# Finer-grained handoffs between normalisation, hologram products, router transposes and logits, with a reordered Vector-engine schedule

A Trainium2 kernel in raw Bass, reviewed for correctness before it was run.

## The reference

~~~python
import numpy as np
import jax
import jax.numpy as jnp
def _softmax(x, axis=-1):
    return jax.nn.softmax(x, axis=axis)
def _gelu(x):
    return jax.nn.gelu(x, approximate=True)
def _silu(x):
    return jax.nn.silu(x)
def _sigmoid(x):
    return jax.nn.sigmoid(x)
def _layernorm(x, axis=-1, eps=1e-05):
    m = jnp.mean(x, axis=axis, keepdims=True)
    v = jnp.var(x, axis=axis, keepdims=True)
    return (x - m) / jnp.sqrt(v + eps)
def _scatter_add(tgt, idx, src, axis=0):
    return tgt.at[idx].add(src)
def _segment_sum(src, seg, n):
    return jax.ops.segment_sum(src, seg, n)
kernel_name = 'mk_sandwich_d1_jaxref_r8_41a33e'
def setup_inputs(seed: int=0):
    np.random.seed(seed)
    _w = jnp.asarray
    def _L0_attn_setup():
        import jax, jax.numpy as jnp
        import numpy as np
        DIM = 128
        def _circ_conv(x, key):
            D = x.shape[-1]
            return jnp.fft.irfft(jnp.fft.rfft(x, axis=-1) * jnp.fft.rfft(key), n=D, axis=-1)
        def _circ_corr(x, key):
            D = x.shape[-1]
            return jnp.fft.irfft(jnp.fft.rfft(x, axis=-1) * jnp.conj(jnp.fft.rfft(key)), n=D, axis=-1)
        key = jax.random.key(seed)
        k0, k1, k2 = jax.random.split(key, 3)
        B, T, D = (4, 256, DIM)
        x = jax.random.normal(k0, (B, T, D), dtype=jnp.float32)
        bind_key = jax.random.normal(k1, (D,), dtype=jnp.float32) * 0.02
        unbind_key = jax.random.normal(k2, (D,), dtype=jnp.float32) * 0.02
        gate = jnp.ones((1,), dtype=jnp.float32)
        decay = jnp.asarray(0.9, dtype=jnp.float32)
        return {'x': x, 'bind_key': bind_key, 'unbind_key': unbind_key, 'gate': gate, 'decay': decay}
    _L0_attn_in = _L0_attn_setup()
    def _L0_ffn_setup():
        import jax, jax.numpy as jnp
        import numpy as np
        S, B, H, F, E, K = (256, 4, 128, 512, 8, 2)
        key = jax.random.key(seed)
        k1, k2, k3, k4 = jax.random.split(key, 4)
        scale_h = 1.0 / np.sqrt(H)
        scale_f = 1.0 / np.sqrt(F)
        return {'x': jax.random.normal(k1, (S, B, H), dtype=jnp.float32), 'router_w': jax.random.normal(k2, (H, E), dtype=jnp.float32) * scale_h, 'w1': jax.random.normal(k3, (E, H, F), dtype=jnp.float32) * scale_h, 'w2': jax.random.normal(k4, (E, F, H), dtype=jnp.float32) * scale_f}
    _L0_ffn_in = _L0_ffn_setup()
    _d = {'L0_attn_x': _L0_attn_in['x'], 'L0_attn_bind_key': _L0_attn_in['bind_key'], 'L0_attn_unbind_key': _L0_attn_in['unbind_key'], 'L0_attn_gate': _L0_attn_in['gate'], 'L0_attn_decay': _L0_attn_in['decay'], 'L0_ffn_router_w': _L0_ffn_in['router_w'], 'L0_ffn_w1': _L0_ffn_in['w1'], 'L0_ffn_w2': _L0_ffn_in['w2']}
    _x0 = _d['L0_attn_x']
    _d['L0_attn_x'] = jax.random.normal(jax.random.fold_in(jax.random.key(seed), 1), (4, 512, 128), dtype=_x0.dtype)
    del _x0
    return _d
def reference(L0_attn_x, L0_attn_bind_key, L0_attn_unbind_key, L0_attn_gate, L0_attn_decay, L0_ffn_router_w, L0_ffn_w1, L0_ffn_w2):
    def _L0_attn_ref(x, bind_key, unbind_key, gate, decay):
        import jax, jax.numpy as jnp
        import numpy as np
        DIM = 128
        def _circ_conv(x, key):
            D = x.shape[-1]
            return jnp.fft.irfft(jnp.fft.rfft(x, axis=-1) * jnp.fft.rfft(key), n=D, axis=-1)
        def _circ_corr(x, key):
            D = x.shape[-1]
            return jnp.fft.irfft(jnp.fft.rfft(x, axis=-1) * jnp.conj(jnp.fft.rfft(key)), n=D, axis=-1)
        B, T, D = x.shape
        bound = _circ_conv(x, bind_key)
        d = jax.nn.sigmoid(decay)
        pos = jnp.arange(T, dtype=x.dtype)
        diff = pos[:, None] - pos[None, :]
        causal = diff >= 0
        decay_matrix = jnp.where(causal, d ** jnp.maximum(diff, 0.0), 0.0)
        hologram = jnp.einsum('ts,bsd->btd', decay_matrix, bound)
        retrieved = _circ_corr(hologram, unbind_key)
        return x + gate * retrieved
    def _L0_ffn_ref(x, router_w, w1, w2):
        import jax, jax.numpy as jnp
        import numpy as np
        S, B, H, F, E, K = (256, 4, 128, 512, 8, 2)
        s, b, h = x.shape
        xt = x.reshape(-1, h)
        logits = xt @ router_w
        probs = jax.nn.softmax(logits, axis=-1)
        top_p, top_i = jax.lax.top_k(probs, K)
        out = jnp.zeros_like(xt)
        for e in range(E):
            gate_e = jnp.sum(jnp.where(top_i == e, top_p, 0.0), axis=-1)
            hidden = jax.nn.gelu(xt @ w1[e], approximate=True)
            out = out + gate_e[:, None] * (hidden @ w2[e])
        return out.reshape(s, b, h)
    x = L0_attn_x
    x = x + _layernorm(_L0_attn_ref(_layernorm(x, axis=-1), L0_attn_bind_key, L0_attn_unbind_key, L0_attn_gate, L0_attn_decay), axis=-1)
    x = x + _layernorm(_L0_ffn_ref(_layernorm(x, axis=-1), L0_ffn_router_w, L0_ffn_w1, L0_ffn_w2), axis=-1)
    return x
_drawn_inputs = setup_inputs
def setup_inputs(seed=0):
    import zlib
    import numpy as np
    out = dict(_drawn_inputs(seed))
    spreads = {}
    factors = {}
    for name, (base, spread) in spreads.items():
        noise = np.random.default_rng([zlib.crc32(name.encode()), seed]).standard_normal(out[name].shape)
        drawn = base * np.exp(spread * noise) if base else spread * noise
        out[name] = jnp.asarray(drawn.astype(out[name].dtype))
    for name, factor in factors.items():
        out[name] = (out[name] * factor).astype(out[name].dtype)
    return out
~~~

## The kernel before

This version passed the check below.

Parts that the change does not touch are left out, as marked.

~~~python
from contextlib import ExitStack
import concourse.bass as bass
from concourse import mybir
P = 128
D = 128
SEQS, SEQ = 4, 512
TOKENS = SEQS * SEQ
TILES = TOKENS // P
CHUNKS = SEQ // P
E, F, K = 8, 512, 2
FC = F // P
EPS = 1e-5
WARMING = 14
LOWEST = -3e38
ROOT_GUESS = 0x5f3759df
REGION = TOKENS + P
FULL_BLOCKS = K * TOKENS // P
BLOCKS = (K * TOKENS + E * (P - 1)) // P
EARLY_SEQS = 2
EARLY = -(-(K * EARLY_SEQS * SEQ - E * (P - 1)) // P)
LATE = BLOCKS - EARLY
SPARE = BLOCKS - FULL_BLOCKS
ROW = D + 2
ADDR, GATE = D, D + 1
RING = 10
ROUNDS = BLOCKS // RING
REST = BLOCKS - ROUNDS * RING
# ... lines 28 to 30 left out
ALU = mybir.AluOpType
ACT = mybir.ActivationFunctionType
AX = mybir.AxisListType
def build(nc, x_in, keys_in, scalars_in, router_in, w1_in, w2_in, out, slots, returned):
    ctx = ExitStack()
    with ctx:
        def sb(name, shape, dt=F32):
            return ctx.enter_context(nc.sbuf_tensor(name, shape, dt))
        def sem(name):
            return ctx.enter_context(nc.semaphore(name))
# ... lines 41 to 44 left out
        x1 = sb("x1", [P, TILES, D])
        holo_t = sb("holo_t", [P, SEQS, SEQ])
        n3_t = sb("n3_t", [P, SEQS, SEQ])
        rows = sb("rows", [P, TILES, K, ROW])
        n3 = rows[:, :, 0, 0:D]
        slot_of = sb("slot_of", [P, TILES, K], I32)
        w1 = sb("w1", [P, E, F])
        w2 = sb("w2", [P, E, FC, D])
        router = sb("router", [P, E])
        ident = sb("ident", [P, P])
        below = sb("below", [P, P], BF16)
        ones = sb("ones", [P, P], BF16)
# ... lines 57 to 66 left out
        toep = [sb(f"toep{i}", [P, 3 * P]) for i in range(2)]
        decay_m = sb("decay_m", [P, SEQ])
        st = [sb(f"st{n}", [P, TILES, 6]) for n in range(4)]
        mv = [sb(f"mv{n}", [P, TILES, 2]) for n in range(4)]
# ... lines 71 to 74 left out
        ROOTS = ((3, 1), (2, 2), (3, 2))
# ... lines 76 to 120 left out
        bank = [ctx.enter_context(nc.psum_tensor(f"bank{i}", [P, 512], F32)) for i in range(8)]
        holo_ps, ret_ps, n3t_ps = bank[0:2], bank[2:4], bank[4:6]
        logit_ps = bank[6][:, 0:CHUNKS * E].rearrange("p (u e) -> p u e", e=E)
        mix_ps = bank[7][:, 0:P]
# ... lines 125 to 144 left out
        mix_mm = sem("mix_mm")
        mix_done = sem("mix_done")
        stats_done = [sem(f"stats_done{i}") for i in range(4)]
        aggr_done = [sem(f"aggr_done{i}") for i in range(4)]
        eps_added = [sem(f"eps_added{i}") for i in range(4)]
        rstd_done = [sem(f"rstd_done{i}") for i in range(4)]
        shift_done = [sem(f"shift_done{i}") for i in range(4)]
        root_step = [sem(f"root_step{i}") for i in range(len(ROOTS))]
        late_shift_done = sem("late_shift_done")
        n1_first = sem("n1_first")
        n1_done = sem("n1_done")
        holo_mm = sem("holo_mm")
        holo_out = sem("holo_out")
        ret_mm = sem("ret_mm")
        mixed_done = sem("mixed_done")
        normed_done = sem("normed_done")
        x1_done = sem("x1_done")
        n3_first = sem("n3_first")
        n3_done = sem("n3_done")
        n3t_mm = sem("n3t_mm")
        n3t_out = sem("n3t_out")
        rows_copied = sem("rows_copied")
        logits_mm = sem("logits_mm")
        logits_out = sem("logits_out")
        ldif_done = sem("ldif_done")
        exp_done = sem("exp_done")
        picks_done = sem("picks_done")
        rank_mm = sem("rank_mm")
        router_step = sem("router_step")
        slots_done = sem("slots_done")
        gates_done = sem("gates_done")
        dispatched = [sem(f"dispatched{i}") for i in range(2)]
        pads_ready = sem("pads_ready")
        spare_padded = sem("spare_padded")
        padded = sem("padded")
        pad_rows_done = sem("pad_rows_done")
        table_step = sem("table_step")
        early_table_done = sem("early_table_done")
        table_done = sem("table_done")
        xg_loaded = [sem(f"xg_loaded{i}") for i in range(RING)]
        xgt_mm = sem("xgt_mm")
        xgt_out = sem("xgt_out")
        w1_ready = sem("w1_ready")
        up_mm = sem("up_mm")
        gelu_done = sem("gelu_done")
        down_mm = sem("down_mm")
        y_done = sem("y_done")
        sends = sem("sends")
        y_sent = [sem(f"y_sent{i}") for i in range(RING)]
        yk_loaded = [sem(f"yk_loaded{i}") for i in range(SEQS)]
        ff_done = sem("ff_done")
        fn_done = sem("fn_done")
        ff_normed = sem("ff_normed")
        fo_done = sem("fo_done")
        stored = sem("stored")
        block = ctx.enter_context(nc.Block())
        x_tiles = x_in.rearrange("s (c p) d -> s p c d", p=P)
        out_tiles = out.rearrange("s (c p) d -> s p c d", p=P)
        def of_seq(s):
            return slice(CHUNKS * s, CHUNKS * (s + 1))
        def tiles_of(s):
            return range(CHUNKS * s, CHUNKS * (s + 1))
        PAIR = 2
        def wait_normed(engine, first, done, s):
            if s == 0:
                engine.wait_ge(first, CHUNKS)
            else:
                engine.wait_ge(done, CHUNKS * s)
        @block.sync
        def _(sp):
            sp.dma_start(scalars[:], scalars_in).then_inc(scalars_loaded, 16)
            for s in range(SEQS):
                sp.dma_start(x[:, of_seq(s), :], x_tiles[s]).then_inc(x_loaded[s], 16)
            sp.dma_start(router[:], router_in).then_inc(router_loaded, 16)
            sp.wait_ge(pads_ready, 2)
            sp.dma_start(slots[E * REGION:E * REGION + SPARE * P, :].rearrange("(b p) c -> p b c", p=P),
                         pads[:, E:, :]).then_inc(spare_padded, 16)
            def load_block(r, j):
                i = j if r is None else r * RING + j
                row = sp.value_load(block_row[0:1, bass.ds(i, 1)], min_val=0,
                                    max_val=E * REGION + (SPARE - 1) * P)
                if r is not None:
                    sp.wait_ge(y_sent[j], r * 16)
                sp.dma_start(xg[j][:], slots[bass.ds(row, P), :]).then_inc(xg_loaded[j], 16)
            sp.wait_ge(early_table_done, 2)
            sp.wait_ge(dispatched[0], 16 * EARLY_SEQS * CHUNKS * K)
            for j in range(EARLY):
                load_block(None, j)
            sp.wait_ge(pad_rows_done, 1)
            for e in range(E):
                first = sp.value_load(pad_row[0:1, e:e + 1], min_val=0, max_val=E * REGION - P)
                sp.dma_start(slots[bass.ds(first, P), :], pads[:, e, :]).then_inc(padded, 16)
            sp.wait_ge(table_done, 2)
            sp.wait_ge(spare_padded, 16)
            sp.wait_ge(padded, 16 * E)
            sp.wait_ge(dispatched[1], 16 * (SEQS - EARLY_SEQS) * CHUNKS * K)
            for j in range(EARLY, RING):
                load_block(None, j)
            with sp.Fori(1, ROUNDS) as r:
                for j in range(RING):
                    load_block(r, j)
            for j in range(REST):
                load_block(ROUNDS, j)
            for j in range(RING):
                sp.wait_ge(y_sent[j], 16 * (ROUNDS + (j < REST)))
            back = returned[0:K * TOKENS, :].rearrange("(s c p k) d -> s p c (k d)", c=CHUNKS, p=P, k=K)
            for s in range(SEQS):
                sp.dma_start(yk[:, of_seq(s), :], back[s]).then_inc(yk_loaded[s], 16)
            for s in range(SEQS):
                sp.wait_ge(fo_done, s + 1)
                sp.dma_start(out_tiles[s], normed[:, of_seq(s), :]).then_inc(stored, 16)
            sp.wait_ge(stored, 16 * SEQS)
        @block.gpsimd
        def _(pool):
            pool.memset(toep[0][:], 0.0).then_inc(zeroed, 1)
            pool.wait_ge(zeroed, 1)
            pool.affine_select(out=toep[0][:, P:], in_=toep[0][:, P:], compare_op=ALU.not_equal, fill=1.0, base=0,
                               pattern=[[-1, 2 * P]], channel_multiplier=1).then_inc(toep_start, 1)
            pool.memset(toep[1][:, 0:P], 0.0).then_inc(toep_start, 1)
            pool.memset(below[:], 1.0).then_inc(router_consts, 1)
            pool.memset(ones[:], 1.0).then_inc(router_consts, 1)
            pool.wait_ge(router_consts, 2)
            pool.affine_select(out=below[:], in_=below[:], compare_op=ALU.is_gt, fill=0.0, base=0,
                               pattern=[[1, P]], channel_multiplier=-1).then_inc(router_consts, 1)
            pool.iota(prefer[:], pattern=[[0, CHUNKS], [-1, E]], base=E, channel_multiplier=0,
                      allow_small_or_imprecise_dtypes=True).then_inc(router_consts, 1)
            pool.iota(region_row[:], pattern=[[REGION, E]], base=0, channel_multiplier=0,
                      allow_small_or_imprecise_dtypes=True).then_inc(router_consts, 1)
            pool.memset(count[:], 0.0).then_inc(router_consts, 1)
            pool.iota(rows[:, :, :, ADDR].bitcast(I32), pattern=[[K * P, TILES], [1, K]], base=0,
                      channel_multiplier=K).then_inc(router_consts, 1)
            pool.memset(minus_half[:], -0.5).then_inc(half_done, 1)
            pool.memset(ident[:], 0.0).then_inc(ident_done, 1)
            pool.wait_ge(ident_done, 1)
            pool.affine_select(out=ident[:], in_=ident[:], compare_op=ALU.not_equal, fill=1.0, base=0,
                               pattern=[[-1, P]], channel_multiplier=1).then_inc(ident_done, 1)
            pool.wait_ge(sig, 3)
# ... lines 282 to 287 left out
            shifts = [0] * 4
            def one_over_std(s, n, with_shift):
                t = of_seq(s)
                shifts[n] += with_shift
# ... lines 292 to 307 left out
                for c, k in lots:
                    t = CHUNKS * s + c
                    pool.indirect_dma_start(
                        out=slots, out_offset=bass.IndirectOffsetOnAxis(ap=slot_of[:, t, k:k + 1], axis=0),
                        in_=rows[:, t, k, :], in_offset=None).then_inc(dispatched[s >= EARLY_SEQS], 16)
            lots = [(c, k) for c in range(CHUNKS) for k in range(K)]
            one_over_std(0, 0, False)
            for s in range(1, SEQS):
                one_over_std(s, 0, True)
            one_over_std(0, 1, False)
            pool.memset(pads[:], 0.0).then_inc(pads_ready, 1)
            one_over_std(0, 2, False)
            one_over_std(1, 1, False)
            pool.wait_ge(pads_ready, 1)
            pool.iota(pads[:, :, ADDR].bitcast(I32), pattern=[[P, E + SPARE]], base=K * TOKENS,
                      channel_multiplier=1).then_inc(pads_ready, 1)
            pool.iota(step_no[:], pattern=[[1, LATE]], base=0, channel_multiplier=0,
                      allow_small_or_imprecise_dtypes=True).then_inc(table_consts, 1)
            for c in range(2):
                pool.memset(cum[c][:], 0.0).then_inc(table_consts, 1)
            pool.memset(used[:], 0.0).then_inc(table_consts, 1)
            pool.memset(used_up_to[:], 0.0).then_inc(table_consts, 1)
            one_over_std(1, 2, True)
            one_over_std(2, 1, False)
            pool.wait_ge(router_consts, 7)
            dispatch(0, lots)
            for s in range(1, SEQS):
                dispatch(s, lots)
            def send(i, j):
                pool.wait_ge(y_done, i + 1 + PAIR)
                pool.sem_inc(sends, 1)
                pool.indirect_dma_start(
                    out=returned,
                    out_offset=bass.IndirectOffsetOnAxis(ap=xg[j][:, ADDR:ADDR + 1].bitcast(I32), axis=0),
                    in_=y[j][:], in_offset=None).then_inc(y_sent[j], 16)
            with pool.Fori(0, ROUNDS) as r:
                for j in range(RING):
                    send(r * RING + j, j)
            for j in range(REST):
                send(ROUNDS * RING + j, j)
            for s in range(SEQS):
                one_over_std(s, 3, s < 2)
        @block.scalar
        def _(act):
            for k in range(2):
                act.dma_start(hankel[:, k, :], bass.AP(keys_in.tensor, 2 * P * k, [[1, P], [1, P]])) \
                    .then_inc(keys_loaded, 16)
            act.wait_ge(scalars_loaded, 16)
            act.activation(dtmp[:, 0:1], scalars[:, 1:2], ACT.Exp, scale=-1.0).then_inc(dexp_done, 1)
            act.wait_ge(mix_mm, 1)
            act.activation(mix[:], mix_ps, ACT.Copy, scale=scalars[:, 0:1]).then_inc(mix_done, 1)
            def normalise(s, n, dst, src, done, tiles=range(CHUNKS)):
                if (s, n) in ROOTS:
                    act.wait_ge(late_shift_done, s - 1)
                else:
                    act.wait_ge(shift_done[n], s + 1 if n == 3 else s)
                for t in tiles_of(s)[tiles.start:tiles.stop]:
                    act.activation(dst[:, t, :], src[:, t, :], ACT.Identity, bias=shift[n][:, t:t + 1],
                                   scale=rstd[n][:, t:t + 1]).then_inc(done, 1)
            def holo_copy(s):
                act.wait_ge(holo_mm, s + 1)
                act.activation(holo_t[:, s, :], holo_ps[s % 2][:], ACT.Copy).then_inc(holo_out, 1)
            def n3t_copy(s):
                act.wait_ge(n3t_mm, s + 1)
                act.activation(n3_t[:, s, :], n3t_ps[s % 2][:], ACT.Copy).then_inc(n3t_out, 1)
            def rows_copy(s):
                wait_normed(act, n3_first, n3_done, s)
                act.activation(rows[:, of_seq(s), 1, 0:D], n3[:, of_seq(s), :], ACT.Copy).then_inc(rows_copied, 1)
            def exps(s):
                act.wait_ge(ldif_done, 2 * (s + 1))
                act.activation(ex[:], ldif[:], ACT.Exp).then_inc(exp_done, 1)
            act.wait_ge(decay_m_done, 1)
            act.wait_ge(dpow_done, 8)
            for c in range(2, CHUNKS):
                act.activation(decay_m[:, P * c:P * (c + 1)], decay_m[:, P:2 * P], ACT.Copy,
                               scale=dpow[:, 5 + c:6 + c]).then_inc(decay_m_done, 1)
            normalise(1, 0, n1, x, n1_done, range(0, 2))
            holo_copy(0)
            normalise(1, 0, n1, x, n1_done, range(2, CHUNKS))
            normalise(2, 0, n1, x, n1_done)
            holo_copy(1)
            normalise(3, 0, n1, x, n1_done)
            holo_copy(2)
            holo_copy(3)
            act.dma_start(w1[:], w1_in.rearrange("e d f -> d e f")).then_inc(w1_loaded, 16)
            act.dma_start(w2[:], w2_in.rearrange("e (c f) d -> f e c d", f=P)).then_inc(w2_loaded, 16)
            for s in range(SEQS):
                if s:
                    normalise(s, 2, n3, x1, n3_done)
                n3t_copy(s)
                rows_copy(s)
                exps(s)
            act.sem_inc(xgt_out, PAIR)
            act.sem_inc(gelu_done, PAIR)
            act.activation(warm[:], scalars[:, 0:1], ACT.Gelu_apprx_tanh)
            def rows_out(i, k):
                act.wait_ge(xgt_mm, i + 1)
                act.wait_ge(up_mm, i + 1)
                act.activation(xg_t[k % 2][:], xgt_ps[k % 2][:, 0:P], ACT.Copy).then_inc(xgt_out, 1)
            def gelu(i, k):
                act.wait_ge(up_mm, i + 1 + PAIR)
                act.wait_ge(down_mm, i + 1)
                act.activation(hid_t[k % 2][:].rearrange("p c t -> p (c t)"), up_ps[k % 2][:],
                               ACT.Gelu_apprx_tanh).then_inc(gelu_done, 1)
            rows_out(0, 0)
            rows_out(1, 1)
            gelu(0, 0)
            with act.Fori(0, ROUNDS) as r:
                for j in range(RING):
                    gelu(r * RING + (j + 1), j + 1)
                    rows_out(r * RING + (j + 2), j)
            for j in range(REST):
                if j + 1 < REST:
                    gelu(ROUNDS * RING + j + 1, j + 1)
                if j + 2 < REST:
                    rows_out(ROUNDS * RING + j + 2, j)
            for s in range(2):
                normalise(s, 3, mixed, n1, fn_done)
        @block.tensor
        def _(pe):
            pe.sem_inc(up_mm, PAIR)
            pe.sem_inc(down_mm, PAIR)
            pe.wait_ge(keys_loaded, 32)
            pe.matmul(mix_ps, hankel[:, 0, :], hankel[:, 1, :], start=True, stop=True).then_inc(mix_mm, 1)
            def warm_up(products):
                for _ in range(products):
                    pe.matmul(bank[5][:, 0:P], hankel[:, 0, :], hankel[:, 1, :], start=True, stop=True)
            warm_up(WARMING)
            pe.wait_ge(decay_m_done, CHUNKS - 1)
            def hologram(s):
                wait_normed(pe, n1_first, n1_done, s)
                if s >= 2:
                    pe.wait_ge(holo_out, s - 1)
                for c in range(CHUNKS):
                    mm = pe.matmul(holo_ps[s % 2][:, P * c:SEQ], n1[:, CHUNKS * s + c, :],
                                   decay_m[:, 0:SEQ - P * c], start=c == 0, stop=c == CHUNKS - 1)
                mm.then_inc(holo_mm, 1)
            def retrieve(s):
                pe.wait_ge(holo_out, s + 1)
                if s >= 2:
                    pe.wait_ge(mixed_done, s - 1)
                for c in range(CHUNKS):
                    mm = pe.matmul(ret_ps[s % 2][:, P * c:P * (c + 1)], holo_t[:, s, P * c:P * (c + 1)], mix[:],
                                   start=True, stop=True)
                mm.then_inc(ret_mm, 1)
            def logits(s):
                wait_normed(pe, n3_first, n3_done, s)
                for c in range(CHUNKS):
                    mm = pe.transpose(n3t_ps[s % 2][:, P * c:P * (c + 1)], n3[:, CHUNKS * s + c, :], ident[:])
                mm.then_inc(n3t_mm, 1)
                pe.wait_ge(n3t_out, s + 1)
                if s:
                    pe.wait_ge(logits_out, s)
                for c in range(CHUNKS):
                    mm = pe.matmul(logit_ps[:, c, :], n3_t[:, s, P * c:P * (c + 1)], router[:],
                                   start=True, stop=True)
                mm.then_inc(logits_mm, 1)
            def ranks(s):
                pe.wait_ge(picks_done, s + 1)
                pe.matmul(rank_ps, below[:], picks[:, s, :, :], start=True, stop=False)
                for c in range(CHUNKS - 1):
                    pe.matmul(rank_ps[:, c + 1:, :], ones[:],
                              picks[:, s, c:c + 1, :].broadcast_to([P, CHUNKS - 1 - c, E]),
                              start=False, stop=c == CHUNKS - 2)
                for c in range(CHUNKS):
                    mm = pe.matmul(total_ps, ones[:], picks[:, s, c, :], start=c == 0, stop=c == CHUNKS - 1)
                mm.then_inc(rank_mm, 1)
            pe.wait_ge(mix_done, 1)
            hologram(0)
            retrieve(0)
            hologram(1)
            hologram(2)
            retrieve(1)
            hologram(3)
            retrieve(2)
            retrieve(3)
            pe.wait_ge(ident_done, 2)
            pe.wait_ge(router_loaded, 16)
            pe.wait_ge(router_consts, 7)
            logits(0)
            for s in range(SEQS):
                ranks(s)
                if s + 1 < SEQS:
                    logits(s + 1)
            def turn_rows(i, r, j, k):
                pe.wait_ge(xg_loaded[j], r * 16 + 16)
                pe.wait_ge(xgt_out, i + 1)
                pe.transpose(xgt_ps[k % 2][:, 0:P], xg[j][:, 0:D], ident[:]).then_inc(xgt_mm, 1)
            def up(i, k):
                pe.wait_ge(w1_ready, i + 1 + PAIR)
                pe.wait_ge(xgt_out, i + 1 + PAIR)
                pe.wait_ge(gelu_done, i + 1)
                for c in range(FC):
                    mm = pe.matmul(up_ps[k % 2][:, P * c:P * (c + 1)], w1_now[k % 2][:, P * c:P * (c + 1)],
                                   xg_t[k % 2][:], start=True, stop=True)
                mm.then_inc(up_mm, 1)
            def expert_of(i):
                return pe.value_load(block_expert[0:1, bass.ds(i, 1)], min_val=0, max_val=E - 1)
            def down(i, k, e):
                pe.wait_ge(gelu_done, i + 1 + PAIR)
                pe.wait_ge(y_done, i + 1)
                for c in range(FC):
                    mm = pe.matmul(y_ps[k % 2][:, 0:D], hid_t[k % 2][:, c, :],
                                   w2[:, bass.ds(e, 1), c, :].rearrange("p a f -> p (a f)"),
                                   start=c == 0, stop=c == FC - 1)
                mm.then_inc(down_mm, 1)
            pe.wait_ge(early_table_done, 2)
            pe.wait_ge(w2_loaded, 16)
            turn_rows(0, 0, 0, 0)
            turn_rows(1, 0, 1, 1)
            up(0, 0)
            with pe.Fori(0, ROUNDS) as r:
                for j in range(RING):
                    e = expert_of(r * RING + j)
                    up(r * RING + (j + 1), j + 1)
                    turn_rows(r * RING + (j + 2), r + (j + 2) // RING, (j + 2) % RING, j)
                    down(r * RING + j, j, e)
            for j in range(REST):
# ... lines 526 to 533 left out
        def _(dve):
# ... lines 535 to 541 left out
            def aggregate(n, s):
                dve.wait_ge(stats_done[n], CHUNKS * (s + 1))
                for t in tiles_of(s):
                    dve.bn_aggr(mv[n][:, t, :], st[n][:, t, :]).then_inc(aggr_done[n], 1)
            def normalise(s, n, dst, src, done):
                dve.wait_ge(rstd_done[n], s + 1)
                for t in tiles_of(s):
                    dve.tensor_scalar(dst[:, t, :], src[:, t, :], mv[n][:, t, 0:1], rstd[n][:, t:t + 1],
                                      ALU.subtract, ALU.mult).then_inc(done, 1)
            def widen(b):
                dve.wait_ge(dpow_done, b)
# ... lines 553 to 561 left out
            for s in range(2):
# ... lines 563 to 568 left out
                if s:
                    normalise(0, 0, n1, x, n1_first)
                aggregate(0, s)
            for s in range(2, SEQS):
# ... lines 573 to 575 left out
            def mix_in(s):
                dve.wait_ge(ret_mm, s + 1)
                wait_normed(dve, n1_first, n1_done, s)
                dve.tensor_tensor(out=mixed[:, of_seq(s), :], in0=ret_ps[s % 2][:].rearrange("p (c d) -> p c d", d=D),
                                  in1=n1[:, of_seq(s), :], op=ALU.add).then_inc(mixed_done, 1)
# ... lines 581 to 586 left out
            ROOT_STEPS = 3 + 3 * 3
            def one_over_std(s, n):
                m, t = ROOTS.index((s, n)), of_seq(s)
                done = root_step[m]
                steps = [0]
                def then(instruction):
                    steps[0] += 1
                    instruction.then_inc(done, 1)
                    dve.wait_ge(done, steps[0])
                dve.wait_ge(aggr_done[n], CHUNKS * (s + 1))
                then(dve.tensor_scalar(root_v[:, m, :], mv[n][:, t, 1], EPS, None, ALU.add))
# ... lines 598 to 615 left out
                if n == 2:
                    dve.scalar_tensor_tensor(out=shift[n][:, t], in0=mv[n][:, t, 0], scalar=-1.0, in1=rstd[n][:, t],
                                             op0=ALU.mult, op1=ALU.mult).then_inc(late_shift_done, 1)
                    yield
            def residual(s):
                if (s, 1) in ROOTS:
                    dve.wait_ge(root_step[ROOTS.index((s, 1))], ROOT_STEPS)
# ... lines 623 to 644 left out
            def wide(v):
                return v.unsqueeze(2).broadcast_to(full)
            def route(s):
                dve.wait_ge(logits_mm, s + 1)
                dve.tensor_copy(lg[:], logit_ps).then_inc(logits_out, 1)
# ... lines 650 to 704 left out
                yield
            def run(*parts):
                parts = list(parts)
                while parts:
                    parts = [p for p in parts if next(p, "ended") != "ended"]
            def chain(*parts):
                for p in parts:
                    yield from p
            def some(part, steps):
                for _ in range(steps):
                    next(part)
            run(mix_in(0))
            run(residual(0))
            mix_1, mix_2, residual_1 = mix_in(1), mix_in(2), residual(1)
            some(mix_1, 4)
            normalise(0, 2, n3, x1, n3_first)
            run(mix_1)
            some(mix_2, 1)
            some(residual_1, 5)
            dve.wait_ge(router_consts, 7)
            run(route(0), chain(residual_1, mix_2))
            run(mix_in(3))
            residual_2 = residual(2)
            some(residual_2, 5)
            tstep = [0]
            def table(instruction):
# ... lines 731 to 733 left out
            def running_sums():
                table(dve.tensor_copy(cum[0][:, 4:], nblk[:]))
                yield
                for b in range(3):
# ... lines 738 to 740 left out
                    yield
            def fill_table(first, blocks, skip, done):
                by_block = [P, blocks, E]
                table(dve.tensor_tensor(out=past[:, 0:blocks, :],
# ... lines 745 to 748 left out
                yield
                dve.tensor_scalar(block_expert[:, first:first + blocks], be[:, 0:blocks], float(E - 1), None,
                                  ALU.min).then_inc(done, 1)
                table(dve.tensor_tensor(out=pastn[:, 0:blocks, :], in0=past[:, 0:blocks, :],
                                        in1=skip[:].unsqueeze(1).broadcast_to(by_block), op=ALU.mult))
                yield
                table(dve.tensor_reduce(out=bn[:, 0:blocks], in_=pastn[:, 0:blocks, :], axis=AX.X, op=ALU.add))
                yield
                table(dve.scalar_tensor_tensor(out=bt[:, 0:blocks], in0=step_no[:, 0:blocks], scalar=used[:, 0:1],
                                               in1=bn[:, 0:blocks], op0=ALU.add, op1=ALU.subtract))
                yield
                table(dve.tensor_scalar(bt[:, 0:blocks], bt[:, 0:blocks], float(P), None, ALU.mult))
                yield
                dve.scalar_tensor_tensor(out=block_row[:, first:first + blocks], in0=be[:, 0:blocks],
                                         scalar=float(REGION), in1=bt[:, 0:blocks], op0=ALU.mult, op1=ALU.add) \
                    .then_inc(done, 1)
                yield
            def early_table():
                settled()
                dve.wait_ge(table_consts, 5)
                table(dve.tensor_copy(cnt_i[:], count[:]))
                yield
                table(dve.tensor_single_scalar(nblk_i[:], cnt_i[:], 7, ALU.arith_shift_right))
                yield
                table(dve.tensor_copy(nblk[:], nblk_i[:]))
                yield
                yield from running_sums()
                yield from fill_table(0, EARLY, nblk, early_table_done)
                dve.wait_ge(early_table_done, 2)
                table(dve.tensor_scalar(used_up_to[:, 1:], cum[1][:, 4:], float(EARLY), None, ALU.min))
                yield
                table(dve.tensor_tensor(out=used[:, 0:E], in0=used_up_to[:, 1:], in1=used_up_to[:, 0:E],
                                        op=ALU.subtract))
                yield
            def late_table():
                settled()
                dve.tensor_tensor(out=pad_row[:], in0=count[:], in1=region_row[:], op=ALU.add) \
                    .then_inc(pad_rows_done, 1)
                table(dve.tensor_scalar(cnt_i[:], count[:], float(P - 1), None, ALU.add))
                yield
                table(dve.tensor_single_scalar(nblk_i[:], cnt_i[:], 7, ALU.arith_shift_right))
                yield
                table(dve.tensor_tensor(out=nblk[:], in0=nblk_i[:], in1=used[:, 0:E], op=ALU.subtract))
                table(dve.tensor_tensor(out=gone[:], in0=nblk[:], in1=used[:, 0:E], op=ALU.add))
                table(dve.tensor_tensor(out=gone[:], in0=gone[:], in1=used[:, 1:], op=ALU.subtract))
                yield
                yield from running_sums()
                yield from fill_table(EARLY, LATE, gone, table_done)
            def fetch(i, k):
                e = dve.value_load(block_expert[0:1, bass.ds(i, 1)], min_val=0, max_val=E - 1)
                dve.wait_ge(up_mm, i + 1)
                dve.tensor_copy(w1_now[k % 2][:], w1[:, bass.ds(e, 1), :].rearrange("p a f -> p (a f)")) \
                    .then_inc(w1_ready, 1)
            def gated(i, r, j):
                dve.wait_ge(down_mm, i + 1 + PAIR)
                if r is not None:
                    dve.wait_ge(y_sent[j], r * 16)
                dve.tensor_scalar(y[j][:], y_ps[j % 2][:, 0:D], xg[j][:, GATE:GATE + 1], None, ALU.mult) \
                    .then_inc(y_done, 1)
            def early_blocks():
                for j in range(EARLY - 2):
                    fetch(j + 2, j)
                    for _ in range(3):
                        yield
                    gated(j, None, j)
                    for _ in range(3):
                        yield
            run(route(1), chain(residual_2, one_over_std(2, 2)), one_over_std(3, 1))
            run(chain(residual(3), one_over_std(3, 2)), early_table())
            run(route(2))
            dve.sem_inc(w1_ready, PAIR)
            dve.sem_inc(y_done, PAIR)
            dve.wait_ge(w1_loaded, 16)
            fetch(0, 0)
            fetch(1, 1)
            run(route(3))
            run(early_blocks(), late_table())
            dve.wait_ge(table_done, 2)
            for j in range(EARLY - 2, RING):
                fetch(j + 2, j)
                gated(j, None, j)
            with dve.Fori(1, ROUNDS) as r:
                for j in range(RING):
                    fetch(r * RING + (j + 2), j)
                    gated(r * RING + j, r, j)
            for j in range(REST):
                if j + 2 < REST:
                    fetch(ROUNDS * RING + j + 2, j)
                gated(ROUNDS * RING + j, ROUNDS, j)
            for s in range(SEQS):
                dve.wait_ge(yk_loaded[s], 16)
                dve.tensor_tensor(out=n1[:, of_seq(s), :], in0=yk[:, of_seq(s), 0:D], in1=yk[:, of_seq(s), D:2 * D],
                                  op=ALU.add).then_inc(ff_done, 1)
                dve.wait_ge(ff_done, s + 1)
                spread(3, s, n1)
                aggregate(3, s)
            for s in range(SEQS):
                if s >= 2:
                    normalise(s, 3, mixed, n1, ff_normed)
                    dve.wait_ge(ff_normed, CHUNKS * (s - 1))
                else:
                    dve.wait_ge(fn_done, CHUNKS * (s + 1))
                dve.tensor_tensor(out=normed[:, of_seq(s), :], in0=mixed[:, of_seq(s), :], in1=x1[:, of_seq(s), :],
                                  op=ALU.add).then_inc(fo_done, 1)
def kernel(**inputs):
    import numpy as np
    import concourse.bacc as bacc
    from concourse.bass_utils import run_bass_kernel_spmd
    a = {n: np.asarray(v) for n, v in inputs.items()}
    back = (-np.arange(2 * P)) % P
    arrays = {
        "x_dram": np.ascontiguousarray(a["L0_attn_x"]),
        "keys_dram": np.stack([a["L0_attn_bind_key"][back], a["L0_attn_unbind_key"][back]]),
        "scalars_dram": np.ascontiguousarray(np.broadcast_to(
            np.concatenate([a["L0_attn_gate"].reshape(1), a["L0_attn_decay"].reshape(1)]), (P, 2))),
        "router_dram": np.ascontiguousarray(a["L0_ffn_router_w"]),
        "w1_dram": np.ascontiguousarray(a["L0_ffn_w1"]),
        "w2_dram": np.ascontiguousarray(a["L0_ffn_w2"]),
    }
    nc = bacc.Bacc("TRN2", target_bir_lowering=False, num_devices=1)
    aps = [nc.dram_tensor(n, v.shape, F32, kind="ExternalInput").ap() for n, v in arrays.items()]
    out = nc.dram_tensor("out_dram", (SEQS, SEQ, D), F32, kind="ExternalOutput").ap()
    slots = nc.dram_tensor("slots_dram", [E * REGION + SPARE * P, ROW], F32, kind="Internal").ap()
    returned = nc.dram_tensor("returned_dram", [K * TOKENS + (E + SPARE) * P, D], F32, kind="Internal").ap()
    build(nc, *aps, out, slots, returned)
    r = run_bass_kernel_spmd(nc, [arrays], core_ids=[0])
    return r.results[0]["out_dram"]
~~~

## The change

The change shortens the waits of the tensor engine in the mixing and routing phases. The hologram products and the router transposes start as soon as each 128-token tile is normalised, not after all four tiles of a sequence. The copy of the transposed tokens out of PSUM is split into two halves so that the first two logit products can start while the second half is still being copied. On the vector engine, the root for sequence 3 moves out of the `route(1)` interleave and runs just before `residual(3)`, so `route(1)` finishes sooner.

~~~diff
--- before.py
+++ after.py
@@ -204,13 +204,13 @@
             return slice(CHUNKS * s, CHUNKS * (s + 1))
         def tiles_of(s):
             return range(CHUNKS * s, CHUNKS * (s + 1))
         PAIR = 2
-        def wait_normed(engine, first, done, s):
+        def wait_normed(engine, first, done, s, tiles=CHUNKS):
             if s == 0:
-                engine.wait_ge(first, CHUNKS)
+                engine.wait_ge(first, tiles)
             else:
-                engine.wait_ge(done, CHUNKS * s)
+                engine.wait_ge(done, CHUNKS * (s - 1) + tiles)
         @block.sync
         def _(sp):
             sp.dma_start(scalars[:], scalars_in).then_inc(scalars_loaded, 16)
             for s in range(SEQS):
@@ -367,10 +367,12 @@
             def holo_copy(s):
                 act.wait_ge(holo_mm, s + 1)
                 act.activation(holo_t[:, s, :], holo_ps[s % 2][:], ACT.Copy).then_inc(holo_out, 1)
             def n3t_copy(s):
-                act.wait_ge(n3t_mm, s + 1)
-                act.activation(n3_t[:, s, :], n3t_ps[s % 2][:], ACT.Copy).then_inc(n3t_out, 1)
+                for h in range(2):
+                    act.wait_ge(n3t_mm, CHUNKS * s + 2 * (h + 1))
+                    half = slice(SEQ // 2 * h, SEQ // 2 * (h + 1))
+                    act.activation(n3_t[:, s, half], n3t_ps[s % 2][:, half], ACT.Copy).then_inc(n3t_out, 1)
             def rows_copy(s):
                 wait_normed(act, n3_first, n3_done, s)
                 act.activation(rows[:, of_seq(s), 1, 0:D], n3[:, of_seq(s), :], ACT.Copy).then_inc(rows_copied, 1)
             def exps(s):
@@ -434,12 +436,12 @@
                     pe.matmul(bank[5][:, 0:P], hankel[:, 0, :], hankel[:, 1, :], start=True, stop=True)
             warm_up(WARMING)
             pe.wait_ge(decay_m_done, CHUNKS - 1)
             def hologram(s):
-                wait_normed(pe, n1_first, n1_done, s)
                 if s >= 2:
                     pe.wait_ge(holo_out, s - 1)
                 for c in range(CHUNKS):
+                    wait_normed(pe, n1_first, n1_done, s, c + 1)
                     mm = pe.matmul(holo_ps[s % 2][:, P * c:SEQ], n1[:, CHUNKS * s + c, :],
                                    decay_m[:, 0:SEQ - P * c], start=c == 0, stop=c == CHUNKS - 1)
                 mm.then_inc(holo_mm, 1)
             def retrieve(s):
@@ -450,16 +452,16 @@
                     mm = pe.matmul(ret_ps[s % 2][:, P * c:P * (c + 1)], holo_t[:, s, P * c:P * (c + 1)], mix[:],
                                    start=True, stop=True)
                 mm.then_inc(ret_mm, 1)
             def logits(s):
-                wait_normed(pe, n3_first, n3_done, s)
                 for c in range(CHUNKS):
-                    mm = pe.transpose(n3t_ps[s % 2][:, P * c:P * (c + 1)], n3[:, CHUNKS * s + c, :], ident[:])
-                mm.then_inc(n3t_mm, 1)
-                pe.wait_ge(n3t_out, s + 1)
+                    wait_normed(pe, n3_first, n3_done, s, c + 1)
+                    pe.transpose(n3t_ps[s % 2][:, P * c:P * (c + 1)], n3[:, CHUNKS * s + c, :], ident[:]) \
+                        .then_inc(n3t_mm, 1)
                 if s:
                     pe.wait_ge(logits_out, s)
                 for c in range(CHUNKS):
+                    pe.wait_ge(n3t_out, 2 * s + 1 + c // 2)
                     mm = pe.matmul(logit_ps[:, c, :], n3_t[:, s, P * c:P * (c + 1)], router[:],
                                    start=True, stop=True)
                 mm.then_inc(logits_mm, 1)
             def ranks(s):
@@ -812,10 +814,10 @@
                         yield
                     gated(j, None, j)
                     for _ in range(3):
                         yield
-            run(route(1), chain(residual_2, one_over_std(2, 2)), one_over_std(3, 1))
-            run(chain(residual(3), one_over_std(3, 2)), early_table())
+            run(route(1), chain(residual_2, one_over_std(2, 2)))
+            run(chain(one_over_std(3, 1), residual(3), one_over_std(3, 2)), early_table())
             run(route(2))
             dve.sem_inc(w1_ready, PAIR)
             dve.sem_inc(y_done, PAIR)
             dve.wait_ge(w1_loaded, 16)
~~~

## The check

The check is the build for the chip, then a run in the instruction-level simulator with its race detector on. The run must end, and the outputs must be finite and agree with the reference within bounds. The ways it can end:

A. it passes
B. a data race: two accesses to the same memory (SBUF, PSUM or DRAM) that nothing orders, a PSUM bank conflict among them
C. a semaphore race: a wait that different increments can meet, or an increment or clear that is not ordered with a wait and can change what the wait sees
D. deadlock or hang: instructions wait on each other for ever, whether the build finds the cycle, the simulator stops, or the run times out
E. NaN or inf turns up in an output or on the way
F. wrong values: finite, but they differ from the reference by more than the check allows
G. a read of memory that was never written or still holds another tile's data, or an access out of bounds
H. the build refuses the kernel: no space, an operand or instruction that the hardware rules do not allow, or a check of the builder such as low-precision accumulation
I. the chip stops the program with an error

## The review, before the run

**PSUM bank of the transposes (`n3t_ps`), highest risk.** `n3t_ps` is `bank[4:6]`, and each bank is a `[P, 512]` fp32 tensor, which is exactly one 2 KiB bank. All four transposes of sequence s go to the single bank `n3t_ps[s % 2]`, at columns 0, 128, 256 and 384.

Before the change, `n3t_mm` rose once, after the fourth transpose, so the scalar engine read the bank only when the tensor engine had finished with it. Now each transpose does `.then_inc(n3t_mm, 1)`, and `n3t_copy` starts its first half at `act.wait_ge(n3t_mm, CHUNKS * s + 2 * (h + 1))`. For s=0, h=0 that is a wait for 2.

At that point transposes 2 and 3 are still to come. They wait only on `wait_normed(pe, n3_first, n3_done, s, c + 1)`, and nothing in `logits` makes them wait for the first `n3t_out`. ACT therefore reads columns 0:256 while PE writes 256:512 of the same bank on the same 128 partitions.

The columns are disjoint, but the bank and quadrants are not. The Trainium skill ("PSUM — Partial Sum Buffer") says such an overlap between two engines is a collision even at disjoint columns, and that ordering must be kept per bank and quadrant.

The overlap is also likely in time. For s≥1, ACT issues its fourth `normalise` and then the first half-copy. That fourth `n3_done` increment is what releases transpose c=3, so the two run together. For s=0, PE proceeds to transpose 2 as DVE delivers the tile, while ACT has been released by count 2. A detector that treats a PSUM bank as the unit reports this at the first sequence; one that compares bytes only would not.

The other PSUM handoffs shown are whole-bank: `holo_mm` and `ret_mm` rise only on the last product, and `logits_mm` guards bank 6.

**Reuse of the transpose banks.** `logits(s+2)` writes the same bank as `logits(s)`. PE has by then waited for `n3t_out` up to 2s+2, so both half-copies are finished. Safe.

**Counts.**
- `n3t_mm`: four per sequence; waits are 4s+2 and 4s+4. They match.
- `n3t_out`: two per sequence; waits `2 * s + 1 + c // 2` give 2s+1 for c=0,1 and 2s+2 for c=2,3. They match the halves.
- `n3_done` and `n1_done`: `CHUNKS * (s - 1) + tiles` counts tiles 1 to 4 of sequence s. ACT produces them in tile order, including the split `range(0, 2)` and `range(2, CHUNKS)`.
- Each of these semaphores has a single incrementing engine, so no wait can be met by the wrong increment.

**Hologram.** The `holo_out` wait now precedes the tile waits. Hologram 2 needs `holo_out` 1 and hologram 3 needs 2; ACT gives both without needing the later product. The accumulation group keeps `start=c == 0` and stays open in its own bank, and `holo_mm` still rises at the end. No cycle found.

**SBUF.** PE reads tile c of `n1` or `n3` while ACT or DVE writes other tiles. PE reads the first half of `n3_t` while ACT writes the second. All are disjoint, and `rows_copy` keeps the full-sequence wait.

**Vector-engine order.** `one_over_std(3, 1)` has its own `root_step[0]` and slice of `root_v`; its visible steps wait on their own count. It now precedes `residual(3)` in one `chain`, and `residual(3)` still waits for `ROOT_STEPS`. `late_shift_done` still rises for (2,2) and then (3,2), as ACT expects. `route(2)` and `route(3)` already ran alone, so `route` does not depend on interleaving. The shown waits give no deadlock.

**Numerics and shapes.** The same products run in the same order, and both 256-column slices match. No new uninitialised read appears.

**Least trusted place:** the first half of `n3t_copy` against transposes 2 and 3 in `logits`.

Chances: A 0.24, B 0.67, C 0.02, D 0.02, E 0.01, F 0.01, G 0.01, H 0.01, I 0.01.

Forecast: B.

## The result

The version failed with a data race.

~~~text
PsumBankConflict: PSUM bank conflict (core 0): Activation READ(bank4) and the earlier PE WRITE(bank4) both use PSUM bank 4, partitions 0-31, and nothing orders them: the earlier instruction is PE instruction #51 and engine Activation is only synchronized with PE instructions through #49. Two engines may not access one 2048-byte PSUM bank within the same 32-partition quadrant at the same time, reads included and whether or not their bytes overlap (here partitions 0-127 on PE and 0-127 on Activation): the bank is one single-ported RAM per partition and the hardware does not arbitrate. On trn2 the NEFF runs to completion and NRT reports TRAINIUM_NC_ERROR_TYPE_PSUM_COLLISION (NRT_EXEC_COMPLETED_WITH_ERR, code 1004), a colliding read can return corrupted data and a colliding Activation or DVE write is mostly dropped; measured for every pairing of a PE write, an Activation read or write and a DVE read or write in one block, clean across quadrants and across banks. Order the two with a semaphore wait, or put them on different banks. (neuron-cc's scheduler fences such pairs, in a pass concourse does not run; Tile serializes the accesses to each PSUM bank.)
Prior Instruction I-1379 :  PE Matmult wait:S[n3_first]>=4 out=[dt.float32@bank4_set+384:[[512, 128], [1, 128]]] in=[dt.float32@ident_set:[[128, 128], [1, 128]], dt.float32@rows_set+780:[[4160, 128], [1, 128]]] start_tensor_calc=True stop_tensor_calc=True is_transpose=True tile_size=(128, 128) tile_position=(0, 0)  update:S[n3t_mm]++1
Current Instruction I-1085 : ACT Activation wait:S[n3t_mm]>=2 out=[dt.float32@n3_t_set:[[2048, 128], [1, 256]]] in=[dt.float32@bank4_set:[[512, 128], [1, 256]], 0, 1, 0] func=ActivationFunctionType.Copy  update:S[n3t_out]++1
~~~

## The repair

A later version passed the same check. Against the failing version:

~~~diff
--- before.py
+++ after.py
@@ -362,22 +362,20 @@
                 else:
                     act.wait_ge(shift_done[n], s + 1 if n == 3 else s)
                 for t in tiles_of(s)[tiles.start:tiles.stop]:
                     act.activation(dst[:, t, :], src[:, t, :], ACT.Identity, bias=shift[n][:, t:t + 1],
                                    scale=rstd[n][:, t:t + 1]).then_inc(done, 1)
             def holo_copy(s):
                 act.wait_ge(holo_mm, s + 1)
                 act.activation(holo_t[:, s, :], holo_ps[s % 2][:], ACT.Copy).then_inc(holo_out, 1)
             def n3t_copy(s):
-                for h in range(2):
-                    act.wait_ge(n3t_mm, CHUNKS * s + 2 * (h + 1))
-                    half = slice(SEQ // 2 * h, SEQ // 2 * (h + 1))
-                    act.activation(n3_t[:, s, half], n3t_ps[s % 2][:, half], ACT.Copy).then_inc(n3t_out, 1)
+                act.wait_ge(n3t_mm, CHUNKS * (s + 1))
+                act.activation(n3_t[:, s, :], n3t_ps[s % 2][:], ACT.Copy).then_inc(n3t_out, 1)
             def rows_copy(s):
                 wait_normed(act, n3_first, n3_done, s)
                 act.activation(rows[:, of_seq(s), 1, 0:D], n3[:, of_seq(s), :], ACT.Copy).then_inc(rows_copied, 1)
             def exps(s):
                 act.wait_ge(ldif_done, 2 * (s + 1))
                 act.activation(ex[:], ldif[:], ACT.Exp).then_inc(exp_done, 1)
             act.wait_ge(decay_m_done, 1)
             act.wait_ge(dpow_done, 8)
             for c in range(2, CHUNKS):
@@ -453,20 +451,20 @@
                                    start=True, stop=True)
                 mm.then_inc(ret_mm, 1)
             def logits(s):
                 for c in range(CHUNKS):
                     wait_normed(pe, n3_first, n3_done, s, c + 1)
                     pe.transpose(n3t_ps[s % 2][:, P * c:P * (c + 1)], n3[:, CHUNKS * s + c, :], ident[:]) \
                         .then_inc(n3t_mm, 1)
                 if s:
                     pe.wait_ge(logits_out, s)
+                pe.wait_ge(n3t_out, s + 1)
                 for c in range(CHUNKS):
-                    pe.wait_ge(n3t_out, 2 * s + 1 + c // 2)
                     mm = pe.matmul(logit_ps[:, c, :], n3_t[:, s, P * c:P * (c + 1)], router[:],
                                    start=True, stop=True)
                 mm.then_inc(logits_mm, 1)
             def ranks(s):
                 pe.wait_ge(picks_done, s + 1)
                 pe.matmul(rank_ps, below[:], picks[:, s, :, :], start=True, stop=False)
                 for c in range(CHUNKS - 1):
                     pe.matmul(rank_ps[:, c + 1:, :], ones[:],
                               picks[:, s, c:c + 1, :].broadcast_to([P, CHUNKS - 1 - c, E]),
~~~

## Which parts matter

Each of these was run through the same check:

- only the part of the repair at lines 371 to 374 (from `for h in range(2):`) of the failing version: deadlocked ("DeadlockException: Deadlock detected! / simulate(): machine quiescent with 56 timeline(s) still parked — deadlock: /   core 0 I-1089: parked on SemWait { wait: SyncWait { sync_type: semaphore, id: 161, ant_name: Some("ldif_done"), wait_mode: sem_ge_imm, wait_value: Some(2), wait_reg: None }, receive_overhead_ns: 8 }")
- only the part of the repair at lines 462 to 463 (from `for c in range(CHUNKS):`) of the failing version: failed with a data race, as before

## Why

**Fault.** In `logits(s)`, all four transposes of a sequence write one PSUM bank, `n3t_ps[s % 2]`, at columns 0, 128, 256 and 384. `n3t_ps` is `bank[4:6]`, and each bank is `[P, 512]` fp32, which is exactly 2048 bytes per partition. The change puts `.then_inc(n3t_mm, 1)` on every transpose and lets the scalar engine start its first half-copy at `act.wait_ge(n3t_mm, CHUNKS * s + 2 * (h + 1))`. For s=0, h=0 that wait is for 2.

A count of 2 is reached by the transposes c=0 and c=1. The transposes c=2 and c=3 wait only on `wait_normed(pe, n3_first, n3_done, s, c + 1)`. Neither waits for the copy, and the copy does not wait for them. Their columns 256 to 511 are disjoint from the copied columns 0 to 255, but the bank and all four quadrants are the same.

**Message.** The PE instruction writes `bank4_set+384` under `S[n3_first]>=4`, so it is s=0, c=3. The Activation reads 256 columns of `bank4_set` under `S[n3t_mm]>=2`, so it is s=0, h=0. The tool says Activation is synchronised with PE through #49, while the write is #51. That gap of two fits the distance from c=1, which completes the count of 2, to c=3.

In the simulated order the write came before the read. The objection is that nothing orders the two, not that they were seen to overlap. The second half-copy waits for 4s+4, so it is ordered after all four transposes.

**Repair.** `act.wait_ge(n3t_mm, CHUNKS * (s + 1))` with one whole-bank copy places every read of the bank after all four writes. For s=0 and s=1 the next transposes into that bank are those of `logits(s+2)`, and PE has passed `pe.wait_ge(n3t_out, s + 1)` by then. The transposes and the copies are therefore ordered, which cures the conflict.

The copy now raises `n3t_out` once per sequence instead of twice, so PE's wait must change with it. The part runs show that both places are needed:

- **Only lines 371 to 374: deadlock.** In ACT's code, `n3t_copy(0)` raises `n3t_out` to 1. Then come `rows_copy(0)` and `exps(0)`, which waits for `ldif_done` 2, and only then `n3t_copy(1)`, which would raise `n3t_out` to 2. In PE's code, `logits(0)` at c=2 waits for `n3t_out` 2 before the last product raises `logits_mm`. On DVE, `route(0)` waits for `logits_mm` 1. ACT is parked on `ldif_done`, as the message says. The lines that raise `ldif_done` are left out; that they follow the `logits_mm` wait in `route` is inferred from this result.
- **Only lines 462 to 463: data race, as before.** The half-copy still starts at a count of 2. The new wait would also let PE read the second half of `n3_t` after one increment, but no run shown reports that separately.

The per-tile `wait_normed`, the per-transpose increments, the finer waits in `hologram` and the reordered `run(...)` lines on DVE all stay in the passing version. On their own they do not fail the check.

**Not settled.** No run shows whether the two accesses would overlap in time, or at which sequence. Keeping the half-copies with the two halves of the transposes in different banks would also remove the shared bank, if one were free; not run.

## On a chip

It can do harm on a chip: the Trainium skill ("PSUM — Partial Sum Buffer") reports that a PE write and a ScalarE read overlapping in one bank and quadrant, disjoint columns included, end with status 1004, and that colliding reads mostly return some wrong data, less of it for smaller footprints. Harm needs a real overlap in time, which no run shows. The code makes one plausible for s≥1, where ACT's fourth `normalise` releases transpose c=3 and the half-copy, if its count is already met, is ACT's next instruction.

## The review in hindsight

The review named the cause and the letter. The deciding step was to treat the bank as the unit of ordering: "The columns are disjoint, but the bank and quadrants are not." Together with the count that releases h=0 at 2, and the remark that "nothing in `logits` makes them wait for the first `n3t_out`", this is the pair the tool printed, at the first sequence as predicted.

The count table was also sound: `n3t_out` at two per sequence against `2 * s + 1 + c // 2` does match. That coupling is why half of the repair alone deadlocked.

The review reserved 0.24 for a pass; the one doubt it names on this point is a detector "that compares bytes only would not" report it. It added that overlap in time was likely, for s≥1 and for s=0. The tool's objection does not rest on that: it reported a write that came earlier than the read, for want of an ordering wait.

## What to carry to other kernels

When a whole-bank PSUM handoff is split so that a reader starts before the last write, check the bank and quadrant, not the columns: every access by another engine to the same bank and quadrant must be ordered with the read by a semaphore wait, on one side or the other, even where no byte is shared. The checker asks for an ordering wait between the two engines, so an unordered write that comes earlier in the simulated run is still a fault. When the number of increments per trip changes on one side, change the matching waits in the same edit; here, changing only the copy turned the race into a deadlock.
